# A change to a kernel

A Trainium2 kernel in raw Bass. Each change is traced through the code before it is run; then its result is given, and at the end why.

## The inputs

The reference program's inputs, by name, type and shape:

~~~text
L0_attn_x: float32 [16, 512, 128]
L0_attn_Wq: float32 [128, 128]
L0_attn_bq: float32 [128]
L0_attn_Wk: float32 [128, 128]
L0_attn_bk: float32 [128]
L0_attn_Wv: float32 [128, 128]
L0_attn_bv: float32 [128]
L0_attn_Wo: float32 [128, 128]
L0_attn_bo: float32 [128]
L0_ffn_gate_w: float32 [8, 128]
L0_ffn_w1: float32 [8, 512, 128]
L0_ffn_w2: float32 [8, 128, 512]
L0_ffn_w3: float32 [8, 512, 128]
~~~

## The kernel

This version passes the check below. Parts that the changes do not touch are left out, as marked.

~~~python
from contextlib import ExitStack
import numpy as np
import concourse.bass as bass
from concourse import mybir
P = 128
NB, L, D = 16, 512, 128
NH = 16
DK = D // NH
NT = NB * L
QC = L // P
HG = 4
NG = NH // HG
VW = 32
PARTS = 3
KR = PARTS * PARTS * DK
MR = 2
E, F = 8, 512
FC = F // P
HALVES = 2
TK = HALVES * P
REGION = NT + TK
FULL = 2 * NT // TK - (E - 1)
TILES = FULL + (2 * NT - FULL * TK) // P + E - 1
ROUTED = NB - 3
FIRST = 2 * ROUTED * L // TK - (E - 1)
ROW = 132
SKIP = 1 << 20
IDLE = 24
EPS = 1e-5
JITTER2 = 0.02
SCALE = float(1.0 / np.sqrt(np.float32(DK)))
BIG = 3.0e38
def layer(nc, xT, x, wqT, wkT, wvT, woT, bq, bk, bv, bo, gateT, w1T, w3T, w2T, out):
    f32, bf16, i32 = mybir.dt.float32, mybir.dt.bfloat16, mybir.dt.int32
    ALU, ACT, AXX = mybir.AluOpType, mybir.ActivationFunctionType, mybir.AxisListType.X
    parts_d = nc.dram_tensor("parts_d", [2, 2, PARTS, DK, NH * L], bf16).ap()
    y_d = nc.dram_tensor("y_d", [2 * NT, D], f32).ap()
    rows_d = nc.dram_tensor("rows_d", [E * REGION + E * TK, ROW], f32).ap()
# ... lines 39 to 42 left out
    with ctx:
        def sb(name, shape, dt=f32):
            return ctx.enter_context(nc.sbuf_tensor(name + "_sb", shape, dt))
        def sem(name):
            return ctx.enter_context(nc.semaphore(name))
        regions = [sb(f"region{n}", [P, E * F]) for n in range(4)]
        QS = [regions[n][:, :].bitcast(bf16).rearrange("p (h q) -> p h q", h=NH) for n in (0, 1)]
        KS = [regions[n][:, :].bitcast(bf16).rearrange("p (h q) -> p h q", h=NH) for n in (2, 3)]
        W1, W3, W2 = regions[0], regions[2], regions[1]
        pt_flat = [sb(f"probs{n}", [P, HG * QC * L]) for n in range(2)]
        PT = [t[:, :].rearrange("p (j c q) -> p j c q", j=HG, c=QC) for t in pt_flat]
# ... lines 54 to 69 left out
        VE = [sb(f"values{n}", [P, QC, NH, VW]) for n in range(2)]
# ... lines 71 to 75 left out
        TN = sb("TN", [P, NG, L // VW, VW])
# ... lines 77 to 85 left out
        LL = sb("logits", [P, 2, QC, E])
# ... lines 87 to 91 left out
        H = sb("H", [P, 2, QC, E])
# ... lines 93 to 104 left out
        XE = [sb(f"sent{n}", [P, QC, 2, ROW]) for n in range(2)]
        padrow = sb("padrow", [P, ROW])
        row_blocks = sb("row_blocks", [P, 2 * TK])
        f_meanvar = sb("final_meanvar", [P, 2, QC, 2])
        f_vareps, f_negmean, f_rstd, f_shift = (sb(f"final_{n}", [P, 2, QC])
# ... lines 110 to 112 left out
        tab = sb("tab", [1, 5, TILES])
        tabc = sb("tabc", [1, 7, E])
        padded = sb("padded", [1, 2, 2 * E])
        tabi, end_i = sb("tabi", [1, E], i32), sb("end_i", [1, E], i32)
        row0_i = sb("row0_i", [1, TILES], i32)
        woff_i = sb("woff_i", [1, TILES], i32)
        def psum(name, banks):
            return ctx.enter_context(nc.psum_tensor(name, [P, banks, L], f32))
        mx_ps = [psum(f"mx_ps{n}", 2) for n in range(2)]
        ring_ps = [psum(f"ring_ps{n}", 1) for n in range(3)]
        acc_ps = psum("acc_ps", 1)
        def carve(n, at, words):
            return pt_flat[n][:, at:at + words]
        RING, YRING = 6, 3
        values_flat = VE[0][:, :, :, :].rearrange("p c h v -> p (c h v)")
        XG = [values_flat[:, n * HALVES * ROW:(n + 1) * HALVES * ROW].rearrange("p (w r) -> p w r", w=HALVES)
              for n in range(RING)]
        parts_flat = [t[:, :, :].rearrange("p t q -> p (t q)").bitcast(f32) for t in qk_parts]
        XGT = [parts_flat[1][:, n * TK:(n + 1) * TK] for n in range(2)]
        XB = [row_blocks[:, 0:TK], row_blocks[:, TK:2 * TK],
              values_flat[:, RING * HALVES * ROW:RING * HALVES * ROW + TK], parts_flat[1][:, 2 * TK:3 * TK]]
        BRING = len(XB)
        at = 0
        SG = [carve(0, at + n * FC * TK, FC * TK).rearrange("p (c q) -> p c q", c=FC) for n in range(2)]
        at += 2 * FC * TK
        HH = [carve(0, at + n * FC * TK, FC * TK).rearrange("p (c q) -> p c q", c=FC) for n in range(2)]
        at += 2 * FC * TK
        YO = [carve(0, at + n * TK, TK).rearrange("p (w d) -> p w d", w=HALVES) for n in range(YRING)]
        W1T, W3T = ([t[:, :] for t in ts] for ts in (xT_sb, full))
        up_ps, lin_ps = (mx_ps[n][:, :, :].rearrange("p k (c q) -> p (k c) q", q=TK) for n in range(2))
        xgt_ps, y_ps = ring_ps[0][:, 0, :], ring_ps[1][:, 0, :]
        def tile_by_expert(first, last):
            words = (last - first) * E
            return [parts_flat[0][0:1, n * words:(n + 1) * words].rearrange("p (t e) -> p t e", e=E) for n in range(2)]
        FRING, RRING = 6, 4
        def carve3(n):
            return carve(1, n * L, L).rearrange("p (c d) -> p c d", c=QC)
        Y0, Y1 = ([carve3(FRING * k + n) for n in range(FRING)] for k in range(2))
        RES = [carve3(2 * FRING + n) for n in range(RRING)]
        sum_ps = [mx_ps[n // 2][:, n % 2, :] for n in range(4)]
        s_weights_qk, s_weights_qk_last = sem("weights_qk"), 16 * 2
        s_biases_qk = sem("biases_qk")
        s_weights, s_weights_last = sem("weights"), 16 * 8
        s_const, s_woh = sem("constants"), sem("halved_wo")
        s_pre, s_logits, s_mags = sem("gate_sum_step"), sem("logits_done"), sem("magnitudes_done")
        s_ones, s_const_dve = sem("rows_of_ones"), sem("constants_dve")
        s_pool_const, s_warm = sem("pool_constant"), sem("functions_loaded")
        s_xT, s_x = [sem(f"xT_loaded{n}") for n in range(2)], sem("x_loaded")
        s_split, s_split_step = sem("qk_split"), sem("qk_split_step")
        s_k0_split, s_k0_step = sem("first_k_split"), sem("first_k_split_step")
        s_parts_stored = [sem(f"{n}_parts_stored") for n in "qk"]
        s_qk_loaded, UNIT_LOADS = [sem(f"qk_loaded{n}") for n in range(2 * NG)], 16 * 2 * PARTS
        s_v_step = sem("values_without_key0")
        s_mx_ready, s_mx_done = sem("mx_ready"), sem("mx_done")
        s_m_split, s_m_split_step = sem("m_split"), sem("m_split_step")
        s_m_loaded = [sem(f"m_loaded{n}") for n in range(2)]
        s_ring_ready, s_ring_done = sem("ring_ready"), sem("ring_done")
        s_pv_ready, s_acc_drained = sem("pv_ready"), sem("acc_drained")
        s_norm, s_at = sem("norm_step"), sem("attn_transposed")
        s_xb, s_ysum = sem("x_plus_bo"), sem("residual_sum")
        s_ln, s_rstd = sem("ln_step"), sem("rstd_done")
# ... lines 174 to 180 left out
        s_turned, s_xgt_ready, s_xgt = sem("rows_turned"), sem("xgt_ready"), sem("xgt_drained")
        s_up, s_lin, s_silu, s_h = sem("up_ready"), sem("lin_ready"), sem("silu_done"), sem("h_done")
        s_w_copied = sem("tile_weights_copied")
        s_y_ready, s_y = sem("y_ready"), sem("y_drained")
        s_y_out = [sem(f"y_scattered{n}") for n in range(YRING)]
        s_f_in = [sem(f"final_loaded{n}") for n in range(FRING)]
        s_f_step, s_f_rstd, s_f_sum = sem("final_step"), sem("final_rstd"), sem("final_sum")
# ... lines 188 to 190 left out
        UNITS, STEPS = NB * NG, 2 * QC
        PERIODS = range(-3 * NG, NB * NG)
        def is_unit(u):
            return 0 <= u < UNITS
        def is_seq(b):
            return 0 <= b < NB
        BEHIND = {(0, 5): ("px", -2), (1, 3): ("v0", 1), (1, 5): ("v1", 1), (2, 3): ("wo0", -1), (2, 5): ("wo1", -1),
                  (3, 1): ("q", 3), (3, 5): ("k", 3)}
        ONCE = {(-2 * NG, 0): ("gc", 0), (-2 * NG + 1, 0): ("gw", 0)}
        ROUTE = {(0, 1): 0, (0, 2): 1, (0, 3): 2, (0, 4): 3, (1, 1): 4, (1, 6): 5}
# ... lines 201 to 218 left out
        TAIL_RING = {(1, 1): ("px", NB - 2), (4, 0): ("wo0", NB - 1), (4, 1): ("wo1", NB - 1),
                     (15, 1): ("px", NB - 1)}
        TAIL = ring_count
# ... lines 222 to 224 left out
        def bank_of(n):
            return ring_ps[n % 3 if n < TAIL else 2][:, 0, :]
        def qk_loaded(u):
            return s_qk_loaded[u % (2 * NG)], UNIT_LOADS * (u // (2 * NG) + 1)
        def split_no(b, which):
            return 2 * b + which - (b > 0)
        def split_done(b, which):
            return (s_k0_split, 1) if (b, which) == (0, 1) else (s_split, split_no(b, which) + 1)
        def halves(t):
            return HALVES if t < FULL else 1
        def rows_in(t):
            return s_xg[t % RING], 16 * (t // RING + 1)
        def blocks_in(t):
            return s_xb_in[t % BRING], 16 * (P // VW) * (t // BRING + 1)
        def rows_out(t):
            return s_y_out[t % YRING], 16 * sum(halves(n) for n in range(t % YRING, t + 1, YRING))
        def is_tile(t):
            return 0 <= t < TILES
        SPARE, SENT = 16, 16 * 2 * QC
        NORM, LN, RT, SENT_STEPS, OFFS = 6, 2 * QC, 20, QC + 3, QC + 1
        block = ctx.enter_context(nc.Block())
        @block.sync
        def _(sp):
            def load_xT(b):
                if is_seq(b - 2):
                    sp.wait_ge(s_ring_ready, ring_at["v1", b - 2] + 1)
                sp.dma_start(xT_sb[b % 2][:, :], xT[:, b * L:(b + 1) * L]).then_inc(s_xT[b % 2], 16)
# ... lines 252 to 261 left out
            def load_x(b):
                if is_seq(b - 1):
                    sp.wait_ge(s_ysum, b)
                sp.dma_start(x_sb[:, :, :], x_b[b]).then_inc(s_x, 16)
            def store_parts(b, which):
                sp.wait_ge(*split_done(b, which))
                if is_seq(b - 2):
                    for g in range(NG):
                        sp.wait_ge(*qk_loaded(NG * (b - 2) + g))
                sp.dma_start(parts_d[b % 2, which].rearrange("t d (h q) -> (d h) t q", q=L),
                             qk_parts[which][:, :, :]).then_inc(s_parts_stored[which], 16)
# ... lines 273 to 291 left out
            def move_negmax(u):
                b, g = divmod(u, NG)
                sp.wait_ge(s_m_split, u + 1)
                for t in range(MR):
                    sp.dma_start(QS[b % 2][KR + t:KR + t + 1, HG * g:HG * (g + 1), :]
                                 .rearrange("o h (c q) -> o (h c) q", c=QC),
                                 negmax_parts[u % 2][:, t, :]).then_inc(s_m_loaded[u % 2], 16)
            def load_weights(u, s_loaded, *weights):
                sp.wait_ge(s_ring_ready, ring_at["st", u, 15] + 1)
                words = slice(E * F // NG * (u % NG), E * F // NG * (u % NG + 1))
                for dst, src in weights:
                    sp.dma_start(dst[:, words], src[:, words]).then_inc(s_loaded, 16)
# ... lines 304 to 324 left out
            def pad_end(e):
                sp.wait_ge(s_ends, 1)
                end = sp.value_load(end_i[0:1, e:e + 1], min_val=0, max_val=E * REGION - TK)
                sp.dma_start(rows_d[bass.ds(end, P), :], padrow[:, :]).then_inc(s_pad, 16)
            load_x(NB - 1)
            sp.wait_ge(s_scattered, SPARE + SENT * ROUTED)
            sp.wait_ge(s_tab_done, 1)
            sp.wait_ge(s_pv_ready, UNITS - NG)
            def first_row(t):
                return sp.value_load(row0_i[0:1, t:t + 1], min_val=0, max_val=E * REGION + (E - 1) * TK)
            def load_blocks(t):
                if t >= BRING:
                    sp.wait_ge(s_turned, t - BRING + 1)
                elif t == BRING - 1:
                    sp.wait_ge(s_parts_stored[1], 16 * NB)
                row = first_row(t)
                for i in range(P // VW):
                    sp.dma_start(XB[t % BRING][VW * i:VW * (i + 1), :].rearrange("s (j r) -> s j r", r=VW),
                                 rows_d[bass.ds(row, TK), VW * i:VW * (i + 1)].rearrange("(j s) r -> s j r", s=VW))\
                      .then_inc(s_xb_in[t % BRING], 16)
            def load_rows(t):
                if t >= RING:
                    sp.wait_ge(*rows_out(t - RING))
                row = first_row(t)
                sp.dma_start(XG[t % RING][:, 0:halves(t), :], rows_d[bass.ds(row, P * halves(t)), :]
                             .rearrange("(w p) r -> p w r", p=P)).then_inc(s_xg[t % RING], 16)
# ... lines 351 to 364 left out
            for t in range(TILES - YRING, TILES):
                sp.wait_ge(*rows_out(t))
            sp.wait_ge(s_pv_ready, UNITS)
            def final_load(b):
                if b >= FRING:
                    sp.wait_ge(s_f_sum, b - FRING + 1)
                for s, rows in enumerate((Y0, Y1)):
                    sp.dma_start(rows[b % FRING], y_f[s, b]).then_inc(s_f_in[b % FRING], 16)
            def final_store(b):
                sp.wait_ge(s_f_norm, b + 1)
                sp.dma_start(out_f[b], RES[b % RRING]).then_inc(s_f_stored[b % RRING], 16)
# ... lines 376 to 385 left out
        def _(pe):
            def ring_bank(*what):
                n = ring_at[what]
                if n >= 3:
                    pe.wait_ge(s_ring_done, n - 2 if n < TAIL else n)
                return bank_of(n)
# ... lines 392 to 404 left out
            def scores(u, i):
                b, g = divmod(u, NG)
                h, c = HG * g + i // QC, i % QC
                bank = ring_bank("st", u, i)
                if i == 0:
                    pe.wait_ge(s_m_loaded[u % 2], 16 * MR * (u // 2 + 1))
                nc.tensor.matmul(bank, KS[b % 2][0:KR + MR, h, P * c:P * (c + 1)],
                                 QS[b % 2][0:KR + MR, h, :], start=True, stop=True).then_inc(s_ring_ready, 1)
            def values(u, c):
                b, g = divmod(u, NG)
                if c == 0:
                    if u > 0:
                        pe.wait_ge(s_acc_drained, u)
                    pe.wait_ge(s_ring_done, ring_at["st", u, 15] + 1)
                    pe.wait_ge(s_v_step, 3 * (b + 1))
                for j in range(HG):
                    last = nc.tensor.matmul(acc_ps[VW * j:VW * (j + 1), 0, :], VE[b % 2][:, c, HG * g + j, :],
                                            PT[u % 2][:, j, c, :], start=(c == 0), stop=(c == QC - 1))
                if c == QC - 1:
                    last.then_inc(s_pv_ready, 1)
            def negmax_to_rows(u):
                bank = ring_bank("mT", u)
                pe.wait_ge(s_mx_done, STEPS * (u + 1))
                nc.tensor.transpose(bank[0:HG * QC, 0:P], rowmax[u % 2][:, :], ident[:, :])\
                  .then_inc(s_ring_ready, 1)
            def behind(name, b):
# ... lines 431 to 443 left out
                elif name == "gw":
                    pe.wait_ge(s_ring_done, ring_at["gc", b] + 1)
                    for n in range(2):
                        last = nc.tensor.matmul(bank[:, E * n:E * (n + 1)], ysum[:, n, :], wvg_sb[:, D:D + E],
                                                start=True, stop=True)
                elif name in ("v0", "v1"):
                    for i in range(QC // 2):
                        c = QC // 2 * int(name[1:]) + i
                        last = nc.tensor.matmul(bank[:, (D + E) * i:(D + E) * (i + 1)], xT_sb[b % 2][:, P * c:P * (c + 1)],
                                                wvg_sb[:, :], start=True, stop=True)
                elif name in ("wo0", "wo1"):
                    pe.wait_ge(s_at, b + 1)
                    if b == 0:
                        pe.wait_ge(s_ring_done, ring_at["gw", 0] + 1)
                    for i in range(QC // 2):
                        c = QC // 2 * int(name[2:]) + i
                        last = nc.tensor.matmul(bank[:, (D + E) * i:(D + E) * (i + 1)], attnT[:, P * c:P * (c + 1)],
                                                wog_sb[:, :], start=True, stop=True)
                elif name == "px":
                    pe.wait_ge(s_rt, RT * b + 12)
                    nc.tensor.matmul(bank[:, 0:QC * E], upper[:, :], Hs[:, :, :], start=True, stop=True)
                    last = nc.tensor.matmul(bank[:, QC * E:2 * QC * E], ones[:, :], Hs[:, :, :],
                                            start=True, stop=True)
                last.then_inc(s_ring_ready, 1)
            pe.wait_ge(s_weights_qk, s_weights_qk_last)
            for p in PERIODS:
                b, g = divmod(p, NG)
                for k in range(STEPS):
# ... lines 472 to 475 left out
                    if p + 2 in (0, 1):
                        for n in range(2):
                            nc.tensor.matmul(acc_ps[:, 0, :], QS[0][0:KR, HG * (p + 2), 0:P],
                                             KS[0][0:KR, HG * (p + 2), :], start=True, stop=True)
                    if is_unit(p):
                        scores(p, 2 * k + 1)
# ... lines 482 to 491 left out
            def small_tile_in(t):
                pe.wait_ge(*rows_in(t))
                for w in range(halves(t)):
                    last = nc.tensor.transpose(xgt_ps[:, TK * (t % 2) + P * w:TK * (t % 2) + P * (w + 1)],
                                               XG[t % RING][:, w, 0:P], ident[:, :])
                last.then_inc(s_xgt_ready, 1)
            def tile_up(t):
                if t < FULL:
                    pe.wait_ge(s_turned, t + 1)
                else:
                    pe.wait_ge(s_xgt, t - FULL + 1)
                pe.wait_ge(s_w_copied, 2 * t + 1)
                if t >= 1:
                    pe.wait_ge(s_silu, t)
                for c in range(FC):
                    n = P * halves(t)
                    last = nc.tensor.matmul(up_ps[:, c, 0:n], W1T[t % 2][:, P * c:P * (c + 1)], XGT[t % 2][:, 0:n],
                                            start=True, stop=True)
                last.then_inc(s_up, 1)
            def tile_lin(t):
                pe.wait_ge(s_w_copied, 2 * t + 2)
                if t >= 1:
                    pe.wait_ge(s_h, t)
                for c in range(FC):
                    n = P * halves(t)
                    last = nc.tensor.matmul(lin_ps[:, c, 0:n], W3T[t % 2][:, P * c:P * (c + 1)], XGT[t % 2][:, 0:n],
                                            start=True, stop=True)
                last.then_inc(s_lin, 1)
            def tile_down(t):
                if t == FIRST:
                    pe.wait_ge(s_tab_done, 3)
                expert = pe.value_load(woff_i[0:1, t:t + 1], min_val=0, max_val=(E - 1) * F)
                if t == 0:
                    pe.wait_ge(s_w2, 16 * NG)
                pe.wait_ge(s_h, t + 1)
                if t >= 2:
                    pe.wait_ge(s_y, t - 1)
                for w in range(halves(t)):
                    at = TK * (t % 2) + D * w
                    for c in range(FC):
                        last = nc.tensor.matmul(y_ps[:, at:at + D], HH[t % 2][:, c, P * w:P * (w + 1)],
                                                W2[:, bass.ds(expert + c * D, D)], start=(c == 0), stop=(c == FC - 1))
                last.then_inc(s_y_ready, 1)
            def beside(t, place):
                if t == 0:
                    for c in (0, 1) if place == 0 else (2, 3):
                        values(UNITS - 1, c)
                if (t, place) in TAIL_RING:
                    behind(*TAIL_RING[t, place])
            pe.wait_ge(s_tab_done, 1)
            pe.wait_ge(s_ring_done, TAIL)
            pe.wait_ge(s_mx_done, STEPS * UNITS)
            for t in range(TILES + 1):
                if is_tile(t):
                    tile_up(t)
                beside(t, 0)
                if FULL <= t + 1 < TILES:
                    small_tile_in(t + 1)
                if is_tile(t - 1):
                    tile_down(t - 1)
                if is_tile(t):
                    tile_lin(t)
                beside(t, 1)
            for n in range(IDLE):
                nc.tensor.matmul(acc_ps[:, 0, :], KS[1][:, 0, 0:P], KS[1][:, 0, :], start=True, stop=True)
            for b in range(NB):
                pe.wait_ge(s_f_in[b % FRING], 16 * 2 * (b // FRING + 1))
                if b >= 4:
                    pe.wait_ge(s_f_norm, b - 3)
                for n, part in enumerate((Y0, Y1)):
                    last = nc.tensor.matmul(sum_ps[b % 4], ident[:, :], part[b % FRING].rearrange("p c d -> p (c d)"),
                                            start=(n == 0), stop=(n == 1))
                last.then_inc(s_f_sum, 1)
        @block.scalar
        def _(act):
            for dst, src in ((bq_sb, bq), (bk_sb, bk)):
                nc.scalar.dma_start(dst[:, :], src).then_inc(s_biases_qk, 16)
            act.wait_ge(s_pool_const, 1)
            nc.scalar.activation(warm[:, :], ones[:, 0:1], ACT.Identity).then_inc(s_warm, 1)
            act.wait_ge(s_biases_qk, 16 * 2)
            def ring_bank(*what):
                act.wait_ge(s_ring_ready, ring_at[what] + 1)
                return bank_of(ring_at[what])
            def exp_chunk(u, i):
                if i == 0 and u >= 2:
                    act.wait_ge(s_pv_ready, u - 1)
                nc.scalar.activation(PT[u % 2][:, i // QC, i % QC, :], ring_bank("st", u, i),
                                     ACT.Exp, scale=SCALE).then_inc(s_ring_done, 1)
            def negmax_rows(u):
                if u >= 2:
                    act.wait_ge(s_m_split, u - 1)
                nc.scalar.activation(negmax[u % 2][:, :], ring_bank("mT", u)[0:HG * QC, 0:P], ACT.Copy)\
                  .then_inc(s_ring_done, 1)
            def behind(name, b):
                if name == "gc":
# ... lines 587 to 623 left out
            def load_first_queries(u):
                act.wait_ge(s_parts_stored[0], 16)
                act.wait_ge(s_ones, 1)
                for a in range(PARTS):
                    rows = slice(PARTS * DK * a, PARTS * DK * (a + 1))
                    nc.scalar.dma_start(QS[0][rows, HG * u:HG * (u + 1), :],
                                        parts_d[0, 0, a, :, HG * u * L:HG * (u + 1) * L].unsqueeze(1)
                                        .to_broadcast([DK, PARTS, HG * L])).then_inc(qk_loaded(u)[0], 16)
            def magnitudes(b):
                act.wait_ge(s_logits, b + 1)
                if b > 0:
                    act.wait_ge(s_rt, RT * b)
                nc.scalar.activation(mags[:, :, :], LL[:, 0, :, :], ACT.Abs).then_inc(s_mags, 1)
            def routing_exp(b):
                act.wait_ge(s_rt, RT * b + 8)
                nc.scalar.activation(expd[:, :, :, :], dist[:, :, :, :], ACT.Exp, scale=-1.0).then_inc(s_expd, 1)
# ... lines 640 to 663 left out
            def copy_weights(t):
                if t >= 2:
                    act.wait_ge(s_lin, t - 1)
                if t == FIRST:
                    act.wait_ge(s_tab_done, 3)
                expert = act.value_load(woff_i[0:1, t:t + 1], min_val=0, max_val=(E - 1) * F)
                for to, held in ((W1T, W1), (W3T, W3)):
                    nc.scalar.activation(to[t % 2], held[:, bass.ds(expert, F)], ACT.Copy, scale=2.0)\
                      .then_inc(s_w_copied, 1)
            def small_tile_in(t):
                act.wait_ge(s_xgt_ready, t - FULL + 1)
                n = P * halves(t)
                nc.scalar.activation(XGT[t % 2][:, 0:n], xgt_ps[:, TK * (t % 2):TK * (t % 2) + n], ACT.Copy)\
                  .then_inc(s_xgt, 1)
# ... lines 678 to 681 left out
            for t in range(TILES):
# ... lines 683 to 685 left out
                if t == 0:
                    act.wait_ge(s_pv_ready, UNITS - 1)
                n = P * halves(t)
                nc.scalar.activation(SG[t % 2][:, :, 0:n], up_ps[:, :, 0:n], ACT.Silu).then_inc(s_silu, 1)
                if FULL <= t + 1 < TILES:
                    small_tile_in(t + 1)
# ... lines 692 to 707 left out
        def _(dve):
            V = nc.vector
            step_of = [0]
            def cst(ins):
                step_of[0] += 1
                ins.then_inc(s_const_dve, 1)
                dve.wait_ge(s_const_dve, step_of[0])
            two_ones = float(np.array([0x3F803F80], np.uint32).view(np.float32)[0])
            V.memset(regions[2][64:P, :], two_ones).then_inc(s_ones, 1)
            def clear(n):
                cst(V.memset(VE[n][:, :, :, :], 0.0))
                cst(V.memset(VE[n][:, :, :, 2 * DK], 1.0))
                cst(V.memset(VE[n][:, :, :, 2 * DK + 1], 1.0))
                cst(V.tensor_scalar(VE[n][:, 0, :, 2 * DK + 1], VE[n][:, 0, :, 2 * DK + 1], notkey0[:, 0:1],
                                    None, ALU.mult))
                cst(V.memset(XE[n][:, :, :, :], 0.0))
# ... lines 724 to 736 left out
            def maxima(u, k):
                n = STEPS * u + k
                if k == 0 and u >= 2:
                    dve.wait_ge(s_ring_ready, ring_at["mT", u - 2] + 1)
                dve.wait_ge(s_mx_ready, n + 1)
                V.tensor_reduce(rowmax[u % 2][:, 2 * k:2 * k + 2], mx_ps[n % 2][:, :, :], axis=AXX, op=ALU.max,
                                negate=True).then_inc(s_mx_done, 1)
            def sums_by_query(u):
                b, g = divmod(u, NG)
                if g == 0 and b > 0:
                    dve.wait_ge(s_norm, NORM * b)
                dve.wait_ge(s_pv_ready, u + 1)
                V.transpose(TN[:, g, :, :].rearrange("p c v -> p (c v)"), acc_ps[:, 0, :]).then_inc(s_acc_drained, 1)
            SUMS = TN[:, :, :, :].rearrange("p g c v -> p (g c) v")
            z, z2 = SUMS[:, :, 2 * DK], SUMS[:, :, 2 * DK + 1]
            r1, r2 = recips[:, 0, :], recips[:, 1, :]
            def reciprocals(b):
                dve.wait_ge(s_acc_drained, NG * (b + 1))
                V.scalar_tensor_tensor(out=r2, in0=z, scalar=1e-9, in1=z2, op0=ALU.mult, op1=ALU.max)\
                 .then_inc(s_norm, 1)
                V.reciprocal(r1, z).then_inc(s_norm, 1)
                dve.wait_ge(s_norm, NORM * b + 1)
                V.reciprocal(r2, r2).then_inc(s_norm, 1)
            def attn_to_rows(b):
                dve.wait_ge(s_norm, NORM * (b + 1))
                if b > 0:
                    dve.wait_ge(s_ring_ready, ring_at["wo1", b - 1] + 1)
                V.transpose(attnT[:, :], attn[:, :, :, :].rearrange("p c g d -> p (c g d)")).then_inc(s_at, 1)
            def ln_stats(b):
                dve.wait_ge(s_ysum, b + 1)
                for c in range(QC):
                    V.bn_stats(stats[:, c, :], ysum[:, c, :]).then_inc(s_ln, 1)
            def ln_moments(b):
                if b > 0:
                    dve.wait_ge(s_sent_step, SENT_STEPS * (b - 1) + QC)
                for c in range(QC):
                    dve.wait_ge(s_ln, LN * b + c + QC)
                    V.bn_aggr(meanvar[:, c, :], stats[:, c, :]).then_inc(s_ln, 1)
            H1, H2 = H[:, 0, :, :], H[:, 1, :, :]
            L1, L2 = LL[:, 0, :, :], LL[:, 1, :, :]
            def per_chunk(x):
                return x.unsqueeze(2).to_broadcast([P, QC, E])
            def per_choice(x):
                return x.unsqueeze(1).to_broadcast([P, 2, QC, E])
            def route(rb, part):
                par = rb % 2
                def rt(n):
                    dve.wait_ge(s_rt, RT * rb + n)
                def best(s, step):
                    V.tensor_reduce(top[:, s, :], LL[:, s, :, :], axis=AXX, op=ALU.max).then_inc(s_rt, 1)
                    rt(step + 1)
                    V.scalar_tensor_tensor(out=dist[:, s, :, :], in0=LL[:, s, :, :], scalar=-1.0,
                                           in1=per_chunk(top[:, s, :]), op0=ALU.mult, op1=ALU.add).then_inc(s_rt, 1)
                def first_of_best(s, step):
                    rt(step)
                    V.scalar_tensor_tensor(out=absl[:, :, :], in0=dist[:, s, :, :], scalar=0.0, in1=rev[:, :, :],
                                           op0=ALU.is_equal, op1=ALU.mult).then_inc(s_rt, 1)
                    rt(step + 1)
                    V.tensor_reduce(rank[:, :], absl[:, :, :], axis=AXX, op=ALU.max).then_inc(s_rt, 1)
# ... lines 796 to 799 left out
                elif part == 1:
# ... lines 801 to 803 left out
                    V.scalar_tensor_tensor(out=L2, in0=H1, scalar=-BIG, in1=L1,
                                           op0=ALU.mult, op1=ALU.add).then_inc(s_rt, 1)
                    rt(6)
                    best(1, 6)
# ... lines 808 to 813 left out
                elif part == 3:
# ... lines 815 to 818 left out
                    V.scalar_tensor_tensor(out=kept[:, :, :, :], in0=factor[:, :, :, :], scalar=JITTER2,
                                           in1=dist[:, :, :, :], op0=ALU.mult, op1=ALU.is_ge).then_inc(s_rt, 1)
                elif part == 4:
                    rt(14)
# ... lines 823 to 841 left out
            def tb(ins):
                step_of_tab[0] += 1
                ins.then_inc(s_tab, 1)
                dve.wait_ge(s_tab, step_of_tab[0])
            cnt, tiles, cum, taken, move, upto, start = (tabc[:, n, :] for n in range(7))
            tile_no, expert, row0, woff = (tab[:, n, :] for n in range(4))
            def whole_tiles(n, rows):
                tb(V.tensor_copy(tabi[:, :], n))
                tb(V.tensor_scalar(tabi[:, :], tabi[:, :], rows.bit_length() - 1, None, ALU.logical_shift_right))
                tb(V.tensor_copy(tiles, tabi[:, :]))
            def running_sum():
                of, into = padded[:, 0, :], padded[:, 1, :]
                tb(V.tensor_copy(of[:, E:2 * E], tiles))
                for shift in (1, 2):
                    tb(V.tensor_tensor(into[:, E:2 * E], of[:, E:2 * E], of[:, E - shift:2 * E - shift], ALU.add))
                    of, into = into, of
                tb(V.tensor_tensor(cum, of[:, E:2 * E], of[:, E - 4:2 * E - 4], ALU.add))
# ... lines 859 to 862 left out
                def by_tile(x):
                    return x.unsqueeze(1).to_broadcast([1, last - first, E])
# ... lines 865 to 872 left out
            def tile_rows(first, last, rows):
                which = slice(first, last)
                no = tab[:, 4, 0:last - first]
                tb(V.tensor_tensor(no, tile_no[:, 0:last - first], no, ALU.add))
                tb(V.tensor_tensor(no, no, start[:, 0:1].to_broadcast([1, last - first]), ALU.add))
                tb(V.tensor_scalar(row0[:, which], expert[:, which], float(REGION), None, ALU.mult))
                tb(V.scalar_tensor_tensor(out=row0[:, which], in0=no, scalar=float(rows), in1=row0[:, which],
                                          op0=ALU.mult, op1=ALU.add))
                tb(V.tensor_copy(row0_i[:, which], row0[:, which]))
                tb(V.tensor_scalar(woff[:, which], expert[:, which], float(E - 1), float(F), ALU.min, ALU.mult))
                V.tensor_copy(woff_i[:, which], woff[:, which]).then_inc(s_tab_done, 1)
            def take(n):
                tb(V.tensor_scalar(upto, cum, float(n), None, ALU.min))
                tb(V.tensor_tensor(upto[:, 1:E], upto[:, 1:E], cum[:, 0:E - 1], ALU.subtract))
                tb(V.tensor_scalar(upto, upto, 0.0, None, ALU.max))
                tb(V.tensor_tensor(taken, taken, upto, ALU.add))
            def first_tables():
                dve.wait_ge(s_parts_stored[0], 16 * NB)
                dve.wait_ge(s_offs, OFFS * ROUTED + 1)
                tb(V.memset(padded[:, :, :], 0.0))
                tb(V.memset(taken, 0.0))
                tb(V.memset(start, 0.0))
                tb(V.tensor_tensor(cnt, offs[0:1, 0, :], eoff[0:1, :], ALU.subtract))
                whole_tiles(cnt, TK)
                running_sum()
                tile_places(0, FIRST)
                tile_rows(0, FIRST, TK)
                take(FIRST)
            def full_by_expert():
                tb(V.tensor_tensor(cnt, offs[0:1, QC, :], eoff[0:1, :], ALU.subtract))
                whole_tiles(cnt, TK)
                tb(V.tensor_tensor(tiles, tiles, taken, ALU.subtract))
                tb(V.tensor_copy(start, taken))
                running_sum()
            def rest_by_expert():
                tb(V.tensor_scalar_add(cnt, cnt, float(P - 1)))
                whole_tiles(cnt, P)
                tb(V.tensor_scalar(start, taken, float(HALVES), None, ALU.mult))
                tb(V.tensor_tensor(tiles, tiles, start, ALU.subtract))
                running_sum()
            for p in PERIODS:
                b, g = divmod(p, NG)
                for k in range(STEPS):
# ... lines 916 to 928 left out
                    if is_seq(b - 2):
                        if (g, k) in ROUTE:
                            route(b - 2, ROUTE[g, k])
                    if (p, k) == (UNITS - 2, 2):
                        first_tables()
            def tail(t):
                if t == 0:
                    sums_by_query(UNITS - 2)
                    route(NB - 2, 0)
                    route(NB - 2, 1)
                elif t == 1:
                    sums_by_query(UNITS - 1)
                    reciprocals(NB - 1)
                    route(NB - 2, 2)
                    route(NB - 2, 3)
                elif t == 2:
                    route(NB - 2, 4)
                elif t == 3:
                    attn_to_rows(NB - 1)
                elif t == 4:
                    route(NB - 2, 5)
                elif t == 6:
                    ln_stats(NB - 1)
                    ln_moments(NB - 1)
                elif t in (12, 13):
                    route(NB - 1, 2 * (t - 12))
                    route(NB - 1, 2 * (t - 12) + 1)
                elif t == 15:
                    route(NB - 1, 4)
                elif t == 19:
                    route(NB - 1, 5)
                elif t == 20:
                    V.tensor_copy(end_i[:, :], offs[0:1, QC, :]).then_inc(s_ends, 1)
                elif t == 22:
                    full_by_expert()
                elif t == 24:
                    tile_places(FIRST, FULL)
                elif t == 26:
                    tile_rows(FIRST, FULL, TK)
                elif t == 28:
                    take(FULL - FIRST)
                elif t == 30:
                    rest_by_expert()
                elif t == 32:
                    tile_places(FULL, TILES)
                elif t == 34:
                    tile_rows(FULL, TILES, P)
            def turn_rows(t):
                dve.wait_ge(*blocks_in(t))
                if t == 0:
                    dve.wait_ge(s_parts_stored[1], 16 * NB)
                if t >= 2:
                    dve.wait_ge(s_lin, t - 1)
                V.transpose(XGT[t % 2][:, :], XB[t % BRING]).then_inc(s_turned, 1)
            turn_rows(0)
            for t in range(TILES + 1):
                if t == 0:
                    tail(t)
                if t + 1 < FULL:
                    turn_rows(t + 1)
                if t > 0:
                    tail(t)
                if is_tile(t - 1):
                    dve.wait_ge(*rows_in(t - 1))
                    dve.wait_ge(s_y_ready, t)
                    if t - 1 >= YRING:
                        dve.wait_ge(*rows_out(t - 1 - YRING))
                    for w in range(halves(t - 1)):
                        at = TK * ((t - 1) % 2) + D * w
                        row = XG[(t - 1) % RING][:, w, :]
                        last = V.scalar_tensor_tensor(out=YO[(t - 1) % YRING][:, w, :], in0=y_ps[:, at:at + D],
                                                      scalar=row[:, D + 1:D + 2], in1=row[:, 0:D],
                                                      op0=ALU.mult, op1=ALU.add)
                    last.then_inc(s_y, 1)
                if is_tile(t):
                    dve.wait_ge(s_silu, t + 1)
                    dve.wait_ge(s_lin, t + 1)
                    n = P * halves(t)
                    V.tensor_tensor(HH[t % 2][:, :, 0:n], lin_ps[:, :, 0:n], SG[t % 2][:, :, 0:n], ALU.mult)\
                     .then_inc(s_h, 1)
            for b in range(NB):
                dve.wait_ge(s_f_sum, b + 1)
                if b >= 2:
                    dve.wait_ge(s_f_step, 2 * QC * (b - 1))
                for c in range(QC):
                    V.bn_stats(f_stats[:, b % 2, c, :], sum_ps[b % 4][:, P * c:P * (c + 1)]).then_inc(s_f_step, 1)
                if b >= 2:
                    dve.wait_ge(s_f_rstd, 3 * (b - 1))
                for c in range(QC):
                    dve.wait_ge(s_f_step, 2 * QC * b + c + 1)
                    V.bn_aggr(f_meanvar[:, b % 2, c, :], f_stats[:, b % 2, c, :]).then_inc(s_f_step, 1)
                dve.wait_ge(s_f_step, 2 * QC * (b + 1))
                V.tensor_scalar(f_vareps[:, b % 2, :], f_meanvar[:, b % 2, :, 1], EPS, None, ALU.add)\
                 .then_inc(s_f_vareps, 1)
        @block.gpsimd
        def _(pool):
            G = nc.gpsimd
            step_of = [0]
            def cst(ins):
                step_of[0] += 1
                ins.then_inc(s_pool_const, 1)
                pool.wait_ge(s_pool_const, step_of[0])
            cst(G.memset(ones[:, :], 1.0))
            cst(G.affine_select(out=ident[:, :], in_=ones[:, :], compare_op=ALU.is_equal, fill=0.0, base=0,
                                pattern=[[-1, P]], channel_multiplier=1))
            cst(G.affine_select(out=upper[:, :], in_=ones[:, :], compare_op=ALU.is_gt, fill=0.0, base=0,
                                pattern=[[1, P]], channel_multiplier=-1))
            cst(G.tensor_scalar(centre[:, :], ident[:, :], -1.0 / D, 2.0, ALU.add, ALU.mult))
            cst(G.memset(minushalf[:, :], -0.5))
            cst(G.iota(rev[:, :, :], pattern=[[0, QC], [-1, E]], base=E, channel_multiplier=0,
                       allow_small_or_imprecise_dtypes=True))
            cst(G.iota(eoff[:, :], pattern=[[REGION // 64, E]], base=0, channel_multiplier=0,
                       allow_small_or_imprecise_dtypes=True))
            cst(G.tensor_scalar(eoff[:, :], eoff[:, :], 64.0, None, ALU.mult))
            cst(G.iota(partition[:, :], pattern=[[0, 1]], base=0, channel_multiplier=1,
                       allow_small_or_imprecise_dtypes=True))
            cst(G.tensor_scalar(notkey0[:, :], partition[:, :], 0.0, None, ALU.is_gt))
            cst(G.iota(dest[:, :, :], pattern=[[NT, 2], [P, QC]], base=0, channel_multiplier=1,
                       allow_small_or_imprecise_dtypes=True))
            cst(G.iota(tab[:, 0, :], pattern=[[1, TILES]], base=0, channel_multiplier=0,
                       allow_small_or_imprecise_dtypes=True))
            cst(G.memset(padrow[:, :], 0.0))
            cst(G.memset(padrow[:, D:D + 1].bitcast(i32), SKIP))
            G.memset(rank[:, :], 0.0).then_inc(s_const, 1)
            def split_negmax(u):
                pool.wait_ge(s_ring_done, ring_at["mT", u] + 1)
                if u >= 2:
                    pool.wait_ge(s_m_loaded[u % 2], 16 * MR * (u // 2))
                G.tensor_copy(negmax_parts[u % 2][:, 0, :], negmax[u % 2][:, :]).then_inc(s_m_split_step, 1)
                pool.wait_ge(s_m_split_step, u + 1)
                G.tensor_tensor(negmax_parts[u % 2][:, 1, :], negmax[u % 2][:, :], negmax_parts[u % 2][:, 0, :],
                                ALU.subtract).then_inc(s_m_split, 1)
# ... lines 1061 to 1073 left out
            def values_without_key0(b):
                VEb = VE[b % 2]
                pool.wait_ge(s_ring_done, ring_at["v1", b] + 1)
                if b == 0:
                    pool.wait_ge(s_weights, s_weights_last)
                G.tensor_tensor(VEb[:, :, :, 0:DK], VEb[:, :, :, DK:2 * DK],
                                bv_sb[:, :].rearrange("p (h d) -> p h d", h=NH).unsqueeze(1)
                                           .to_broadcast([P, QC, NH, DK]), ALU.add).then_inc(s_v_step, 1)
                pool.wait_ge(s_v_step, 3 * b + 1)
                G.tensor_scalar(VEb[:, 0, :, DK:2 * DK], VEb[:, 0, :, 0:DK], notkey0[:, 0:1], None,
                                ALU.mult).then_inc(s_v_step, 1)
                G.tensor_copy(VEb[:, 1:QC, :, DK:2 * DK], VEb[:, 1:QC, :, 0:DK]).then_inc(s_v_step, 1)
            def normalise(b):
                SUMS = TN[:, :, :, :].rearrange("p g c v -> p (g c) v")
                def by_head(t):
                    return t[:, :, :, :].rearrange("p g c d -> p (g c) d")
                def per_head(n):
                    return recips[:, n, :].unsqueeze(2).to_broadcast([P, NG * L // VW, DK])
                pool.wait_ge(s_norm, NORM * b + 3)
                G.tensor_tensor(by_head(T1), SUMS[:, :, 0:DK], per_head(0), ALU.mult).then_inc(s_norm, 1)
                G.tensor_tensor(by_head(T2), SUMS[:, :, DK:2 * DK], per_head(1), ALU.mult).then_inc(s_norm, 1)
                pool.wait_ge(s_norm, NORM * b + 5)
                if b > 0:
# ... lines 1097 to 1099 left out
            def add_bo(b):
                pool.wait_ge(s_x, 16 * (b + 1))
                if b == 0:
                    pool.wait_ge(s_weights, s_weights_last)
                G.tensor_tensor(x_sb[:, :, :], x_sb[:, :, :],
                                bo_sb[:, :].unsqueeze(1).to_broadcast([P, QC, D]), ALU.add).then_inc(s_xb, 1)
            def residual(b):
                pool.wait_ge(s_ring_done, ring_at["wo1", b] + 1)
                if b > 0:
                    pool.wait_ge(s_logits, b)
                G.tensor_tensor(pregate[:, :, :], attn_out[:, :, D:D + E], xgate[b % 3][:, :, :], ALU.add)\
                 .then_inc(s_pre, 1)
                pool.wait_ge(s_xb, b + 1)
                if b > 0:
                    pool.wait_ge(s_sent_step, SENT_STEPS * b)
                G.tensor_tensor(ysum[:, :, :], attn_out[:, :, 0:D], x_sb[:, :, :], ALU.add).then_inc(s_ysum, 1)
            def inverse_deviation(b):
                pool.wait_ge(s_ln, LN * (b + 1))
                G.tensor_scalar(rstd[:, :], meanvar[:, :, 1], EPS, 4.0, ALU.add, ALU.mult).then_inc(s_rstd, 1)
                pool.wait_ge(s_rstd, 2 * b + 1)
                pool.wait_ge(s_pre, 2 * b + 1)
# ... lines 1121 to 1128 left out
                G.tensor_tensor(LL[:, 0, :, :], pregate[:, :, :],
                                rstd[:, :].unsqueeze(2).to_broadcast([P, QC, E]), ALU.mult).then_inc(s_logits, 1)
            def send_x(b):
                pool.wait_ge(s_rstd, 2 * (b + 1))
# ... lines 1133 to 1135 left out
                for c in range(QC):
                    G.tensor_scalar(first[:, c, :], ysum[:, c, :], meanvar[:, c, 0:1], rstd[:, c:c + 1],
                                    ALU.subtract, ALU.mult).then_inc(s_sent_step, 1)
                pool.wait_ge(s_sent_step, SENT_STEPS * b + QC)
                G.tensor_copy(second, first).then_inc(s_sent_step, 1)
# ... lines 1141 to 1144 left out
            def count_rows(b):
                pool.wait_ge(s_ring_done, ring_at["px", b] + 1)
                if b > 0:
                    pool.wait_ge(s_rt, RT * (b - 1) + 18)
                if b == ROUTED + 1:
                    pool.wait_ge(s_tab_done, 1)
                if b > 0:
                    pool.wait_ge(s_offs, OFFS * b)
                G.tensor_copy(offs[:, 0, :], offs[:, QC, :] if b > 0 else eoff[:, :]).then_inc(s_offs, 1)
                for c in range(QC):
                    pool.wait_ge(s_offs, OFFS * b + 1 + c)
                    G.tensor_tensor(offs[:, c + 1, :], offs[:, c, :], prefix[:, 1, c, :], ALU.add).then_inc(s_offs, 1)
            def scatter(b, s, chunks=range(QC)):
                pool.wait_ge(s_rt, RT * (b + 1))
                pool.wait_ge(s_sent_step, SENT_STEPS * (b + 1))
                for c in chunks:
                    G.indirect_dma_start(rows_d, bass.IndirectOffsetOnAxis(ap=pos[b % 2][:, s, c:c + 1], axis=0),
                                         XE[b % 2][:, c, s, :], None).then_inc(s_scattered, 16)
# ... lines 1163 to 1200 left out
            def chunk(n):
                return n // QC, range(n % QC, n % QC + 1)
            def tail(t):
                b = NB - 1
                if t == 0:
                    add_bo(b)
                elif t == 1:
                    normalise(b)
                elif t == 2:
                    count_rows(b - 1)
                elif t == 5:
                    residual(b)
                elif t == 7:
                    inverse_deviation(b)
                elif t == 17:
                    send_x(b)
                elif t == 18:
                    count_rows(b)
                elif 20 <= t < 20 + 2 * QC:
                    scatter(b, *chunk(t - 20))
                if 6 <= t < 6 + 2 * QC:
                    scatter(b - 1, *chunk(t - 6))
            for t in range(TILES):
                tail(t)
                pool.wait_ge(s_y, t + 1)
                for w in range(halves(t)):
                    G.indirect_dma_start(y_d, bass.IndirectOffsetOnAxis(
                        ap=XG[t % RING][:, w, D:D + 1].bitcast(i32), axis=0), YO[t % YRING][:, w, :], None,
                        bounds_check=2 * NT - 1, oob_is_err=False).then_inc(s_y_out[t % YRING], 16)
            for b in range(NB):
                n = b % 2
                pool.wait_ge(s_f_step, 2 * QC * (b + 1))
                if b >= 2:
                    pool.wait_ge(s_f_norm, b - 1)
                G.tensor_scalar(f_negmean[:, n, :], f_meanvar[:, n, :, 0], -1.0, None, ALU.mult).then_inc(s_f_rstd, 1)
                pool.wait_ge(s_f_vareps, b + 1)
                G.tensor_tensor(f_rstd[:, n, :], f_vareps[:, n, :], minushalf[:, :], ALU.pow).then_inc(s_f_rstd, 1)
                pool.wait_ge(s_f_rstd, 3 * b + 2)
                G.tensor_tensor(f_shift[:, n, :], f_negmean[:, n, :], f_rstd[:, n, :], ALU.mult).then_inc(s_f_rstd, 1)
_SHAPES = {
    "xT": (D, NT), "x": (NT, D), "wqT": (D, D), "wkT": (D, D), "wvT": (D, D), "woT": (D, D),
# ... lines 1242 to 1244 left out
def kernel(**inputs):
# ... lines 1246 to 1249 left out
    def by_element(t):
        return t.reshape(NH, DK, -1).swapaxes(0, 1).reshape(t.shape)
# ... lines 1252 to 1264 left out
    args = [nc.dram_tensor(k, list(_SHAPES[k]), mybir.dt.float32, kind="ExternalInput").ap() for k in _SHAPES]
    out = nc.dram_tensor("out", [NT, D], mybir.dt.float32, kind="ExternalOutput").ap()
# ... lines 1267 to 1270 left out
~~~

## The check

Each version is built for the chip and then run in the instruction-level simulator with its race detector on. The run must end, and the outputs must be finite and agree with the reference within bounds. A version can fail by a data race, a semaphore race, a deadlock, NaN or inf, wrong values, a read of memory that it has not written, or a refusal by the build. The simulator fills memory that was never written with NaN and refuses most reads of bytes that still belong to an earlier tile.

## Change 1, to the kernel above

~~~diff
--- before.py
+++ after.py
@@ -140,7 +140,7 @@
         YO = [carve(0, at + n * TK, TK).rearrange("p (w d) -> p w d", w=HALVES) for n in range(YRING)]
         W1T, W3T = ([t[:, :] for t in ts] for ts in (xT_sb, full))
         up_ps, lin_ps = (mx_ps[n][:, :, :].rearrange("p k (c q) -> p (k c) q", q=TK) for n in range(2))
-        xgt_ps, y_ps = ring_ps[0][:, 0, :], ring_ps[1][:, 0, :]
+        xgt_ps, y_ps = ring_ps[0][:, 0, :], [ring_ps[1][:, 0, :], acc_ps[:, 0, :]]
         def tile_by_expert(first, last):
             words = (last - first) * E
             return [parts_flat[0][0:1, n * words:(n + 1) * words].rearrange("p (t e) -> p t e", e=E) for n in range(2)]
@@ -524,12 +524,13 @@
                 if t == 0:
                     pe.wait_ge(s_w2, 16 * NG)
                 pe.wait_ge(s_h, t + 1)
+                if t == 1:
+                    pe.wait_ge(s_acc_drained, UNITS)
                 if t >= 2:
                     pe.wait_ge(s_y, t - 1)
                 for w in range(halves(t)):
-                    at = TK * (t % 2) + D * w
                     for c in range(FC):
-                        last = nc.tensor.matmul(y_ps[:, at:at + D], HH[t % 2][:, c, P * w:P * (w + 1)],
+                        last = nc.tensor.matmul(y_ps[t % 2][:, D * w:D * (w + 1)], HH[t % 2][:, c, P * w:P * (w + 1)],
                                                 W2[:, bass.ds(expert + c * D, D)], start=(c == 0), stop=(c == FC - 1))
                 last.then_inc(s_y_ready, 1)
             def beside(t, place):
@@ -547,10 +548,10 @@
                 beside(t, 0)
                 if FULL <= t + 1 < TILES:
                     small_tile_in(t + 1)
+                if is_tile(t):
+                    tile_lin(t)
                 if is_tile(t - 1):
                     tile_down(t - 1)
-                if is_tile(t):
-                    tile_lin(t)
                 beside(t, 1)
             for n in range(IDLE):
                 nc.tensor.matmul(acc_ps[:, 0, :], KS[1][:, 0, 0:P], KS[1][:, 0, :], start=True, stop=True)
@@ -988,24 +989,23 @@
                     turn_rows(t + 1)
                 if t > 0:
                     tail(t)
+                if is_tile(t):
+                    dve.wait_ge(s_silu, t + 1)
+                    dve.wait_ge(s_lin, t + 1)
+                    n = P * halves(t)
+                    V.tensor_tensor(HH[t % 2][:, :, 0:n], lin_ps[:, :, 0:n], SG[t % 2][:, :, 0:n], ALU.mult)\
+                     .then_inc(s_h, 1)
                 if is_tile(t - 1):
                     dve.wait_ge(*rows_in(t - 1))
                     dve.wait_ge(s_y_ready, t)
                     if t - 1 >= YRING:
                         dve.wait_ge(*rows_out(t - 1 - YRING))
                     for w in range(halves(t - 1)):
-                        at = TK * ((t - 1) % 2) + D * w
                         row = XG[(t - 1) % RING][:, w, :]
-                        last = V.scalar_tensor_tensor(out=YO[(t - 1) % YRING][:, w, :], in0=y_ps[:, at:at + D],
+                        last = V.scalar_tensor_tensor(out=YO[(t - 1) % YRING][:, w, :], in0=y_ps[(t - 1) % 2][:, D * w:D * (w + 1)],
                                                       scalar=row[:, D + 1:D + 2], in1=row[:, 0:D],
                                                       op0=ALU.mult, op1=ALU.add)
                     last.then_inc(s_y, 1)
-                if is_tile(t):
-                    dve.wait_ge(s_silu, t + 1)
-                    dve.wait_ge(s_lin, t + 1)
-                    n = P * halves(t)
-                    V.tensor_tensor(HH[t % 2][:, :, 0:n], lin_ps[:, :, 0:n], SG[t % 2][:, :, 0:n], ALU.mult)\
-                     .then_inc(s_h, 1)
             for b in range(NB):
                 dve.wait_ge(s_f_sum, b + 1)
                 if b >= 2:
~~~

### Trace

1. The hunks, in diff order.
   - `y_ps` becomes a list: `ring_ps[1]` for even tiles, `acc_ps` for odd tiles.
   - `tile_down`: tile 1 gains `pe.wait_ge(s_acc_drained, UNITS)`. The output is `y_ps[t % 2]`, columns `D*w`, instead of halves of one bank.
   - PE loop: `tile_lin(t)` now precedes `tile_down(t - 1)`.
   - DVE loop: the HH product of tile t now precedes the YO step of tile t-1, which reads `y_ps[(t - 1) % 2]`.

2. Shapes. `acc_ps` is `[P, 1, L]` f32, one 2 KiB bank, so `acc_ps[:, 0, :]` is [128, 512]. A full tile uses columns 0:128 and 128:256, a small tile only 0:128. Each YO instruction has one PSUM tensor (`in0`) and SBUF operands from `row`; each HH instruction has one PSUM tensor, `lin_ps`. The Trainium skill's PSUM page allows VectorE one PSUM tensor input, so both are legal.

3. Constants. FULL = 2*8192//256 - 7 = 57. TILES = 57 + (16384 - 14592)//128 + 7 = 57 + 14 + 7 = 78. FIRST = 52 - 7 = 45. The last tile is 77, an odd one.

4. Entry to `acc_ps`: can tile 1 overwrite the sums of the last attention unit? `values(UNITS - 1, c)` runs in `beside(0, 0)` and `beside(0, 1)`, then raises `s_pv_ready` to UNITS. DVE `tail(1)` runs `sums_by_query(UNITS - 1)`, whose transpose raises `s_acc_drained` to UNITS. PE reaches `tile_down(1)` at t=2 and waits for that value. The transpose is placed in DVE iteration 1, before its HH(1), so the wait can be met. The added wait closes this.

5. `ring_ps[1]` for even tiles: `pe.wait_ge(s_ring_done, TAIL)` precedes the loop, and later ring entries take bank 2 through `bank_of`. No other printed user remains.

6. Middle trip, t=10. PE: up(10), lin(10) after `s_h` >= 10, down(9) after `s_h` >= 10 and `s_y` >= 8. DVE: HH(10) after `s_silu` and `s_lin` >= 11, then YO(9) after `s_y_ready` >= 10. Down(10), at t=11, needs `s_h` >= 11, which no longer implies YO(9). Does it collide with that read? Tile 10 writes `ring_ps[1]` and tile 9 is read from `acc_ps`; tile 8, in the same bank as 10, is covered by `s_y` >= 9. Different banks do not collide.

7. HH reuse: HH(10) overwrites slot 0, read by down(8). DVE waited for `s_y_ready` >= 9 at YO(8) in iteration 9. SG(10): PE issues up(10) after lin(9), which waited `s_h` >= 9, so HH(8) had read slot 0; the wait for `s_up` in the scalar loop is among the left-out lines. `lin_ps` is guarded by `s_h` >= t in `tile_lin`. These reuses hold on the printed lines.

8. Deadlock: YO(t-1) now needs HH(t), hence silu(t) and lin(t). lin(t) needs HH(t-1) from the previous DVE iteration; down(t-1) needs `s_y` only to t-2. No cycle appears. The scalar tail lines around `Silu` are left out, so whether one waits there for gpsimd's `tail(t)` cannot be read.

9. Last trip, t=78. `tile_up` and `tile_lin` are skipped; `tile_down(77)` writes `y_ps[1]`, that is `acc_ps` columns 0:128, and raises `s_y_ready` to 78. `beside(78, ...)` does nothing. PE then runs `for n in range(IDLE):` with `nc.tensor.matmul(acc_ps[:, 0, :], ...)`, 24 matmuls over all 512 columns. On DVE, YO(77) waits `s_y_ready` >= 78 and reads `acc_ps` columns 0:128.

10. Is anything holding the idle matmuls back until YO(77) has read? Their code has no wait. The most recent PE wait on YO is in `tile_down(77)`: `s_y` >= 76, meaning YO(75). Nothing on PE waits for `s_y` = 78 before the IDLE loop; `s_f_in` comes after it. Before the change, `acc_ps` held nothing live there and the idle writes were harmless.

11. Effect: the matmuls follow at once in the PE queue, while DVE needs a semaphore crossing before reading. The skill's PSUM page says a TensorE write and a VectorE read in one bank and quadrant at once raise an error, with no arbitration. The overwrite could also spoil tile 77's live rows, if it has any, but the unordered access itself exists on every schedule.

12. Weighing. Entry and steady state are closed by `s_acc_drained` and the two banks. The exit is open: the idle matmuls' writes to `acc_ps` are unordered with YO(77). That is a certain race, ahead of any wrong value from it. The forecast is a data race in PSUM after the last tile.

Verdict before the run: it fails with a data race (chance of passing: 4 in 100).

### Result

The version failed with a data race.

~~~text
PsumBankConflict: PSUM bank conflict (core 0): DVE READ(acc_ps) and the earlier PE WRITE(acc_ps) both use PSUM bank 7, partitions 0-31, and nothing orders them: the earlier instruction is PE instruction #4570 and engine DVE is only synchronized with PE instructions through #4550.
Prior Instruction I-13779 :  PE Matmult out=[dt.float32@acc_ps_set:[[512, 128], [1, 512]]] in=[dt.bfloat16@region3_sb_set:[[8192, 128], [1, 512]], dt.bfloat16@region3_sb_set:[[8192, 128], [1, 128]]] start_tensor_calc=True stop_tensor_calc=True tile_size=(128, 128) tile_position=(0, 0) 
Current Instruction I-21570 : DVE TensorScalarPtr wait:S[y_scattered2]>=704 out=[dt.float32@probs0_sb_set+4608:[[8192, 128], [1, 128]]] in=[dt.float32@acc_ps_set:[[512, 128], [1, 128]], dt.float32@values0_sb_set+1449:[[2048, 128], [1, 1]], dt.float32@values0_sb_set+1320:[[2048, 128], [1, 128]]] op0=AluOpType.mult reverse0=False op1=AluOpType.add reverse1=False apply_transpose=False is_tensor_scalar_addr=False is_scalar_tensor_tensor=True is_tensor_tensor_scan=False negate_second_output=False  update:S[y_drained]++1
~~~

## Trying a fix

Step 10 found it. The earlier `PE WRITE(acc_ps)`, #4570, is an idle matmul; the DVE read, slot `y_scattered2`>=704, is YO(77). DVE is synchronized only through #4550. The idle output needs another bank: in `ring_ps[0]` every read is already awaited.

~~~diff
--- before.py
+++ after.py
@@ -555,5 +555,5 @@
                 beside(t, 1)
             for n in range(IDLE):
-                nc.tensor.matmul(acc_ps[:, 0, :], KS[1][:, 0, 0:P], KS[1][:, 0, :], start=True, stop=True)
+                nc.tensor.matmul(xgt_ps, KS[1][:, 0, 0:P], KS[1][:, 0, :], start=True, stop=True)
             for b in range(NB):
                 pe.wait_ge(s_f_in[b % FRING], 16 * 2 * (b // FRING + 1))
~~~

`tile_up(77)` waits for `s_xgt` >= 21, which covers all 21 small-tile copies out of `xgt_ps`; later ring entries use bank 2, and the final sums use `mx_ps`. The idle output is never read. The failing read was the last YO, so the tile loop's earlier accesses had run without complaint. The final sums still have to pass: tile 77's reads of `mx_ps` precede them through `s_h` >= 78, and their code is unchanged. Chance of passing: 95 in 100.

The patched version passed the check.

The run confirms that moving the idle output to `ring_ps[0]` removes the conflict and leaves none that the check finds; the patched version was not run on a chip. The patch cures the fault: no wait is added, and the second bank for odd tiles and the new order of `tile_lin`, `tile_down` and the HH product all stay. It gives up nothing of the change, and no other printed place needs mending.

## Why change 1 failed

The deciding rule, stated by both the message and the Trainium skill's PSUM page, is that two engines must not touch one bank and quadrant unordered. Before the change the same idle loop was safe. The only live contents of `acc_ps` were then attention sums, and the last of them is drained in DVE `tail(1)`, which the waits for `s_h` in the tile loop order before the idle matmuls.

On a chip, overlap raises `PSUM_COLLISION` and colliding reads return wrong data, so it is harmful there too.

The trace in hindsight. The forecast was right. Steps 9 and 10 decided it, and both hold: tile 77 sits in `acc_ps`, and the idle matmuls have no wait that covers its read. Step 7's reuse of SG and step 8's absence of a deadlock partly rest on left-out scalar lines. The last sentence of step 7, that these reuses hold on the printed lines, therefore claims too much: the scalar engine's wait for `s_up`, on which the reuse of SG depends, is not printed. The patched version, which keeps the reordering and both banks, passed, so the check finds entry, bank alternation and order sound. Whether tile 77 carries live rows remains open, and the race does not depend on it.

To carry over. When a change moves live data into a PSUM bank used elsewhere as scratch, check every other access to the same bank and quadrants, those before and after the loop included. Confirm that waits, direct or through a chain, order each such access by another engine against the new writes and reads, or move the scratch writes to a bank whose reads are already awaited.
